# A change to a kernel

A Trainium2 kernel in raw Bass. Each change is traced through the code before it is run; then its result is given, and at the end why.

## The inputs

From the reference program:

~~~python
kernel_name = 'mk_macaron_d2_jaxref_r4_fb6e44'
~~~

The reference program's inputs, by name, type and shape:

~~~text
L0_attn_x: float32 [4, 1024, 256]
L0_attn_W_attn: float32 [768, 256]
L0_attn_W_proj: float32 [256, 256]
L0_ffn_kernel: float32 [256, 256]
L0_ffn_bias: float32 [256]
L0_ffn_a: float32 [256, 16]
L0_ffn_b: float32 [16, 256]
L1_attn_W_qkv: float32 [768, 256]
L1_attn_W_out: float32 [256, 256]
L1_attn_b_out: float32 [256]
L1_ffn_r1_w: float32 [128, 262]
L1_ffn_r1_b: float32 [128]
L1_ffn_r2_w: float32 [32, 128]
L1_ffn_w_up: float32 [32, 1024, 256]
L1_ffn_w_down: float32 [32, 256, 512]
L1_ffn_a_up: float32 [16, 256, 256]
L1_ffn_a_down: float32 [16, 256, 128]
~~~

## The kernel

This version passes the check below. Parts that the changes do not touch are left out, as marked.

~~~python
import collections
import itertools
from contextlib import ExitStack
import concourse.bass as bass
from concourse import mybir
ALU = mybir.AluOpType
ACT = mybir.ActivationFunctionType
F32 = mybir.dt.float32
BF16 = mybir.dt.bfloat16
I32 = mybir.dt.int32
AX_X = mybir.AxisListType.X
RMAX = bass.bass_isa.ReduceOp.max
P = 128
BATCH, SEQ, C = 4, 1024, 256
TOKENS = BATCH * SEQ
TILES = TOKENS // P
CC = C // P
GT = 4
GROUP = GT * P
GROUPS = TILES // GT
LN_EPS = 1e-5
class Shared:
    pass
class Stage:
    def __init__(self, nc, name):
        self.nc, self.name, self.ctx, self.sems = nc, name, ExitStack(), []
    def sb(self, name, shape, dt=F32):
        return self.ctx.enter_context(self.nc.sbuf_tensor(f"{self.name}_{name}", shape, dt))
    def sem(self, name):
        self.sems.append(self.nc.alloc_semaphore(name=f"{self.name}_{name}"))
        return self.sems[-1]
    def close(self):
        self.ctx.close()
        self.nc.clear_and_free_semaphores(self.sems)
        self.nc.all_engine_barrier()
class Chain:
    def __init__(self, eng, sem):
        self.eng, self.sem, self.base, self.n = eng, sem, 0, 0
    def link(self, ins):
        ins.then_inc(self.sem, 1)
        self.n += 1
        self.eng.wait_ge(self.sem, self.base + self.n)
    def enter(self, turn, per):
        self.outer, self.per = self.base + self.n, per
        self.base, self.n = turn * per + self.outer, 0
# ... lines 46 to 120 stand in the diff
    return ins
def mean_and_var(nc, chain, stats, mean, var, tmp):
    m0, m1, v0, v1 = (stats[:, :, i] for i in (1, 4, 2, 5))
    nc.vector.tensor_tensor(mean, m0, m1, ALU.add)
    nc.vector.tensor_tensor(tmp, m0, m1, ALU.subtract)
    chain.link(nc.vector.tensor_tensor(var, v0, v1, ALU.add))
    nc.vector.tensor_scalar(mean, mean, 0.5, None, ALU.mult)
    nc.vector.tensor_scalar(var, var, 1.0 / C, None, ALU.mult)
    chain.link(nc.vector.scalar_tensor_tensor(out=tmp, in0=tmp, scalar=0.25, in1=tmp, op0=ALU.mult, op1=ALU.mult))
    chain.link(nc.vector.tensor_tensor(var, var, tmp, ALU.add))
def layernorm_var(nc, chain, s, made):
    mean_and_var(nc, chain, s.stats, s.mean[:], s.veps[:], s.vtmp[:])
    nc.vector.tensor_scalar(s.veps[:], s.veps[:], LN_EPS, None, ALU.add).then_inc(made, 1)
def rstd_of(nc, s):
    return nc.gpsimd.tensor_tensor(s.rstd[:], s.veps[:], s.mhalf[:], ALU.pow)
def normalize(nc, s, xn, tile0):
    for k in range(GT):
        ins = nc.vector.tensor_scalar(xn[:, k, :], s.x[:, tile0 + k, :], s.mean[:, bass.ds(tile0 + k, 1)],
                                      s.rstd[:, bass.ds(tile0 + k, 1)], ALU.subtract, ALU.mult)
    return ins
def transpose_group(nc, s, bank, xn):
    for c in range(CC):
# ... lines 143 to 232 stand in the diff
    s.stats = nc.alloc_sbuf_tensor("x_stats", [P, TILES, 6], F32)
    s.mean = nc.alloc_sbuf_tensor("mean", [P, TILES], F32)
    s.vtmp = nc.alloc_sbuf_tensor("var_tmp", [P, TILES], F32)
    s.veps = nc.alloc_sbuf_tensor("var_eps", [P, TILES], F32)
    s.rstd = nc.alloc_sbuf_tensor("rstd", [P, TILES], F32)
    s.mhalf = nc.alloc_sbuf_tensor("minus_half", [P, TILES], F32)
    s.ident = nc.alloc_sbuf_tensor("ident", [P, P], F32)
    s.identb = nc.alloc_sbuf_tensor("ident_bf16", [P, P], BF16)
    s.ffn_w = nc.alloc_sbuf_tensor("ffn_w", [P, CC, C], F32)
    s.ffn_bias = nc.alloc_sbuf_tensor("ffn_bias", [P, C], F32)
    s.ps = nc.alloc_psum_tensor("psum", [P, 8, 512], F32)
HEADS, HD = 16, 16
QUAD = 4
QUADS = HEADS // QUAD
BT = SEQ // P
BG = SEQ // GROUP
SETS = SEQ // 2
SC = SETS // P
MASKED = -1e30
# ... lines 252 to 255 left out
class Use:
    def __init__(self, bank, n, per):
        self.bank, self.n, self.per = bank, n, per
    def before(self, turn):
        return turn * self.per[self.bank] + self.n + 1
    def after(self, turn):
        return turn * self.per[self.bank] + self.n + 2
class Banks:
    def __init__(self, st):
        self.full = [st.sem(f"bank{b}_full") for b in range(8)]
        self.taken = [st.sem(f"bank{b}_taken") for b in range(8)]
        self.per = [0] * 8
    def start(self, eng):
        for count in self.full + self.taken:
            eng.sem_inc(count, 1)
    def use(self, bank):
# ... lines 272 to 278 stand in the diff
    o.v_aug = sb("v_aug", [P, BATCH * SC * HEADS * (HD + 1) + HD])
    o.tail_l = sb("tail_l", [P, BATCH, BT, HEADS])
    o.mask_ts = sb("mask_ts", [P, 2, P], BF16)
    o.mask_st = sb("mask_st", [P, 2 * P], BF16)
    o.tail_count = sb("tail_count", [P, BT])
    o.q_first = sb("q_first", [P, QUAD, SEQ], BF16)
    o.k_first = sb("k_first", [P, QUAD, SETS], BF16)
# ... lines 286 to 294 stand in the diff
    return o.v_aug[:, at:at + n].rearrange("p (h d) -> p h d", d=HD + 1)
def load_quad(sp, o, n, k_hat, q_hat, landed):
    b, q = n // QUADS, n % QUADS
    rows = slice(q * QUAD * HD, (q + 1) * QUAD * HD)
    for i, part in enumerate(K_PARTS):
        sp.dma_start(k_hat[i * HD:(i + 1) * HD], o.k_parts[b, part, rows].rearrange("(h d) t -> d h t", d=HD)).then_inc(landed, 16)
    for i, part in enumerate(Q_PARTS):
        sp.dma_start(q_hat[i * HD:(i + 1) * HD], o.q_parts[b, part, rows].rearrange("(h d) t -> d h t", d=HD)).then_inc(landed, 16)
def attention_front(nc, s, o, wqkv_dram):
    st = Stage(nc, "attnf")
    sb, sem = st.sb, st.sem
    w = sb("w", [P, CC, 3 * C])
    wq, wk, wv = (w[:, :, i * C:(i + 1) * C] for i in range(3))
    xn = sb("xn", [P, BT, C])
    xnT = sb("xnT", [P, 2, CC, SEQ])
# ... lines 310 to 313 left out
    q_part = sb("q_part", [P, 2, NPART, CC, SEQ], BF16)
    k_part = sb("k_part", [P, 2, NPART, CC, SETS], BF16)
# ... lines 316 to 324 stand in the diff
    def use():
        return banks.use(next(ring) % 8)
# ... lines 327 to 332 left out
    for b in range(BATCH):
# ... lines 334 to 341 left out
        for k in range(BT // 2):
            u_vt[b, k] = use()
        for f in range(CC):
            u_k[b, f] = use()
# ... lines 346 to 354 stand in the diff
    first_in = sem("first_in")
    with nc.Block(no_gpsimd_drain=True) as block:
        @block.sync
        def _(sp):
            banks.start(sp)
            sp.dma_start(w[:], wqkv_dram.rearrange("(k p) f -> p k f", p=P)).then_inc(w_in, 16)
# ... lines 361 to 376 left out
            for z in range(2):
                sp.wait_ge(q_out[z], 16 * NPART * BATCH // 2)
                sp.wait_ge(k_out[z], 16 * NPART * BATCH // 2)
            sp.wait_ge(vt_out, 16 * BATCH)
            sp.wait_ge(first_in, 16 * (len(K_PARTS) + len(Q_PARTS)))
# ... lines 382 to 423 stand in the diff
                    for c in range(CC):
                        pool.wait_ge(taken[u_T[b, g, c].bank], u_T[b, g, c].after(0))
# ... lines 426 to 432 left out
                chain.link(nc.gpsimd.tensor_tensor(t4[:, :, 2], t4[:, :, 1], x4[:, :, 2], ALU.add))
                nc.gpsimd.tensor_tensor(t4[:, :, 3], t4[:, :, 2], x4[:, :, 3], ALU.add).then_inc(tails_made, 1)
# ... lines 435 to 442 stand in the diff
                        for c in range(CC):
                            v.wait_ge(full[u_T[b - 1, g, c].bank], u_T[b - 1, g, c].after(0))
                for g in range(BG):
                    normalize(nc, s, xn[:, GT * g:GT * g + GT], BT * b + GT * g).then_inc(normed, 1)
            def sets(b):
# ... lines 448 to 467 left out
                nc.vector.tensor_tensor(setT[:, z, :, 3, 63:64], setT[:, z, :, 1, P - 1:P], setT[:, z, :, 3, P - 1:P],
                                        ALU.add).then_inc(sets_made, 1)
# ... lines 470 to 482 left out
            def products(b):
# ... lines 484 to 486 left out
                for g in range(BG):
                    for f in range(CC):
                        u = u_kt[b, g, f]
                        v.wait_ge(full[u.bank], u.after(0))
# ... lines 491 to 500 stand in the diff
                    norm(b + 1)
# ... lines 502 to 507 left out
                nc.vector.tensor_copy(o.tail_l[:, b].rearrange("p t h -> p (t h)"),
                                      s.ps[:, u.bank, 0:BT * HEADS]).then_inc(taken[u.bank], 1)
        @block.tensor
        def _(pe):
            def mm_group(u, pairs):
                pe.wait_ge(taken[u.bank], u.before(0))
# ... lines 514 to 517 left out
            def turn(b):
                for g in range(BG):
                    pe.wait_ge(normed, BG * b + g + 1)
                    for c in range(CC):
                        u = u_T[b, g, c]
                        pe.wait_ge(taken[u.bank], u.before(0))
# ... lines 524 to 527 left out
            def batch(b):
# ... lines 529 to 538 left out
                pe.wait_ge(tails_made, b + 1)
# ... lines 540 to 548 left out
                pe.wait_ge(sets_made, b + 1)
# ... lines 550 to 558 left out
                pe.wait_ge(taken[u.bank], u.before(0))
                for k in range(BT):
# ... lines 561 to 576 stand in the diff
        def _(act):
            def evac(u, out, src, scale=None):
# ... lines 579 to 584 left out
            def turned(b):
                if b >= 2:
                    act.wait_ge(sets_made, b - 1)
                    act.wait_ge(tails_made, b - 1)
                for g in range(BG):
# ... lines 590 to 596 stand in the diff
                    act.wait_ge(q_split, NPART * (b - 1))
# ... lines 598 to 614 left out
                    evac(u_k[b, f], kT[:, f, :], s.ps[:, u_k[b, f].bank, :])
# ... lines 616 to 622 stand in the diff
    sb, sem = st.sb, st.sem
    RQ, NPROB = 5, 8
    NQ = BATCH * QUADS
# ... lines 626 to 628 left out
    top = sb("top", [P, 2, BT, HEADS])
# ... lines 630 to 645 left out
        at = {}
# ... lines 647 to 654 left out
        at = backs()
# ... lines 656 to 674 left out
    banks = Banks(st)
    full, taken = banks.full, banks.taken
    u_a, u_b, u_o, u_m, u_ot, u_ont, u_out, na, nb = {}, {}, {}, {}, {}, {}, {}, 0, 0
# ... lines 678 to 699 left out
    dve, probs_used, m_split, tl_ready, tail_exp, weighted, tailv_made, on_made, ones_made = (
        sem(n) for n in ("dve", "probs_used", "m_split", "tl_ready", "tail_exp", "weighted", "tailv_made", "on_made", "ones_made"))
# ... lines 702 to 705 left out
    with nc.Block(no_gpsimd_drain=True) as block:
        @block.sync
        def _(sp):
# ... lines 709 to 735 left out
        def _(pool):
# ... lines 737 to 753 left out
        def _(v):
# ... lines 755 to 789 left out
            def normal(b, k):
# ... lines 791 to 796 left out
                if n >= 2:
                    before = u_ont[(n - 2) // BT, (n - 2) % BT]
# ... lines 799 to 808 left out
            def update(b, k):
                u = u_out[b, k]
                v.wait_ge(full[u.bank], u.after(0))
                xk = s.x[:, BT * b + k, :]
                nc.vector.tensor_tensor(xk, xk, s.ps[:, u.bank, 0:C], ALU.add).then_inc(taken[u.bank], 1)
                v.wait_ge(taken[u.bank], u.after(0))
                nc.vector.bn_stats(s.stats[:, BT * b + k, :], xk)
# ... lines 816 to 834 left out
        def _(pe):
# ... lines 836 to 985 left out
EXPERTS, INTER, GROUPS_A, A_INTER = 32, 512, 16, 128
CAP = int(1.25 * TOKENS / EXPERTS)
# ... lines 988 to 992 left out
EQ = 4
# ... lines 994 to 1002 left out
COLS = PT * P
# ... lines 1004 to 1008 left out
SIDE, HOTS = 4, 8
# ... lines 1010 to 1012 left out
        self.loaded, self.pool_chain = st.sem("loaded"), st.sem("router_chain")
# ... lines 1014 to 1025 left out
        s, ints, pool_chain = self.s, self.ints, self.pool_chain
        chain = Chain(pool, pool_chain)
        at = 0
        for out, pattern, base, step in ((s.e_down, [[-1, EXPERTS]], EXPERTS, 0),
                                         (s.tile_no, [[1, 2 * TILES]], 0, 0), (s.row_no, [[0, 1]], 1, 1)):
# ... lines 1031 to 1064 left out
def alloc_moe(nc, s):
    sb = nc.alloc_sbuf_tensor
# ... lines 1067 to 1077 left out
    s.half = sb("half", [P, TILES], F32)
# ... lines 1079 to 1084 left out
    s.x_sum = nc.dram_tensor("x_sum", (TOKENS + SPARE, C), F32, kind="Internal").ap()
class Moe:
    def __init__(self, nc, s, name, up_dram, down_dram, aup_dram, adown_dram, out=None):
        self.st = st = Stage(nc, name)
# ... lines 1089 to 1097 left out
        self.w_in = [st.sem(f"w_in{k}") for k in range(EQ)]
# ... lines 1099 to 1102 left out
        st = self.st
# ... lines 1104 to 1110 left out
        self.xg = st.sb("xg", [P, 2, ST_TILES, ROW])
        self.x_in = [[st.sem(f"x_in{q}_{i}") for i in range(len(TWO))] for q in range(2)]
# ... lines 1113 to 1130 left out
    def __init__(self, nc, s, m, half, earlier=None):
        self.nc, self.s, self.m, self.half = nc, s, m, half
        st, name = m.st, f"c{half}_"
        def sb(n, shape, dt=F32):
            return st.sb(name + n, shape, dt)
# ... lines 1136 to 1143 left out
        self.steps, self.level, self.quota, self.one = (sb(n, [P, 1]) for n in ("steps", "level", "quota", "one"))
        self.count, self.base = sb("count", [P, 2]), sb("base", [P, 2])
# ... lines 1146 to 1160 left out
        self.bank, self.score_bank = 4, 6 + half
# ... lines 1162 to 1164 left out
        self.chain = Chain(v, self.dve)
# ... lines 1166 to 1224 left out
        ones = self.one[:].broadcast_to([P, COLS])
# ... lines 1226 to 1251 left out
        shape = [P, HOTS // SIDE, CAP, SIDE]
# ... lines 1253 to 1257 left out
        nc, s, m, chain = self.nc, self.s, self.m, self.chain
# ... lines 1259 to 1272 left out
        first, second = of_pick[:, :, :, 0], of_pick[:, :, :, 1]
        chain.link(nc.vector.scalar_tensor_tensor(out=token[:], in0=held[:, 0], scalar=float(P), in1=held[:, 1],
                                                  op0=ALU.mult, op1=ALU.add))
        chain.link(nc.vector.tensor_scalar(second, of_quad, float(TOKENS), None, ALU.is_gt))
        chain.link(nc.vector.scalar_tensor_tensor(out=of_quad, in0=second, scalar=-float(TOKENS), in1=of_quad,
                                                  op0=ALU.mult, op1=ALU.add))
# ... lines 1279 to 1374 left out
        sb, sem = st.sb, st.sem
        self.xn = sb("r_xn", [P, self.RING, GT, C])
        self.xnT = sb("r_xnT", [P, 2, CC, GROUP])
        self.size = sb("r_size", [P, 2, GT, C])
# ... lines 1379 to 1391 left out
        self.full, self.taken = banks.full, banks.taken
# ... lines 1393 to 1400 left out
    def rstd(self, pool, g):
        s, sl = self.s, slice(GT * g, GT * g + GT)
        pool.wait_ge(self.var_made, g + 1)
        self.nc.gpsimd.tensor_tensor(s.rstd[:, sl], s.veps[:, sl], s.mhalf[:, sl], ALU.pow).then_inc(self.rstd_made, 1)
# ... lines 1405 to 1408 left out
    def var(self, chain, g):
        nc, s, sl = self.nc, self.s, slice(GT * g, GT * g + GT)
        mean_and_var(nc, chain, s.stats[:, sl], s.mean[:, sl], s.veps[:, sl], s.vtmp[:, sl])
        nc.vector.tensor_scalar(s.veps[:, sl], s.veps[:, sl], LN_EPS, None, ALU.add).then_inc(self.var_made, 1)
    def moments(self, v, chain, g):
        nc, s, sl = self.nc, self.s, slice(GT * g, GT * g + GT)
# ... lines 1415 to 1428 left out
        ins = self.nc.vector.tensor_scalar(self.xn[:, g % self.RING, k, :], s.x[:, tile, :], s.mean[:, tile:tile + 1],
                                           s.rstd[:, tile:tile + 1], ALU.subtract, ALU.mult)
# ... lines 1431 to 1506 left out
        for before in (self.u_x[g, 0], self.u_x[g, 1], self.u_s[g]):
# ... lines 1508 to 1527 left out
    st = Stage(nc, name)
    xn = st.sb("xn", [P, 2, GT, C])
    xnT = st.sb("xnT", [P, 2, CC, GROUP])
    shift = st.sb("shift", [P, TILES])
    r = RouterFront(nc, st, s, m)
    sem = st.sem
    all_var, all_rstd, shifted, normed, biased, dve = (sem(n) for n in ("all_var", "all_rstd", "shifted", "normed", "biased", "dve"))
    banks = Banks(st)
    r.bind(banks)
    full, taken = banks.full, banks.taken
# ... lines 1538 to 1542 left out
    u_t, u_m, ring = {}, {}, itertools.count()
# ... lines 1544 to 1550 left out
    with nc.Block(no_gpsimd_drain=True) as block:
        @block.sync
        def _(sp):
            banks.start(sp)
            for g in range(GROUPS):
                r.store(sp, g)
            r.stored(sp)
# ... lines 1558 to 1604 left out
            def turn(g):
                u = u_t[g]
                pe.wait_ge(normed, g + 1)
                pe.wait_ge(taken[u.bank], u.before(0))
                transpose_group(nc, s, u.bank, xn[:, g % 2]).then_inc(full[u.bank], 1)
# ... lines 1610 to 1634 left out
            def norm(g):
                if g >= 2:
                    act.wait_ge(full[u_t[g - 2].bank], u_t[g - 2].after(0))
                for k in range(GT):
                    tile = GT * g + k
                    ins = nc.scalar.activation(xn[:, g % 2, k, :], s.x[:, tile, :], ACT.Identity,
                                               bias=shift[:, tile:tile + 1], scale=s.rstd[:, tile:tile + 1])
                ins.then_inc(normed, 1)
            def copy(g):
                u = u_t[g]
                act.wait_ge(full[u.bank], u.after(0))
                if g >= 2:
                    act.wait_ge(full[u_m[g - 2].bank], u_m[g - 2].after(0))
                nc.scalar.copy(xnT[:, g % 2], s.ps[:, u.bank:u.bank + 2, :]).then_inc(taken[u.bank], 1)
# ... lines 1649 to 1669 left out
    sb, sem = st.sb, st.sem
    prob, (pick1, pick2) = m.prob, m.pick
    first, second = m.choices
    at = list(itertools.accumulate((TILES * EXPERTS, TILES * (ROW - C), 8 * TILES, CAP), initial=0))
# ... lines 1674 to 1677 left out
    dve, shifted, exped, zeroed, second_best, shared, shares_out, cleared, counted = (
        sem(n) for n in ("dve", "shifted", "exped", "zeroed", "second_best", "shared", "shares_out", "cleared", "counted"))
# ... lines 1680 to 1726 left out
        chain = Chain(v, dve)
# ... lines 1728 to 1730 left out
        top, total, best2, exp2, k1, m1, m2 = (col[:, i, :] for i in range(7))
# ... lines 1732 to 1736 left out
        chain.link(nc.vector.scalar_tensor_tensor(out=pick1[:], in0=key[:], scalar=0.0, in1=down, op0=ALU.is_ge, op1=ALU.mult))
# ... lines 1738 to 1740 left out
        chain.link(nc.vector.scalar_tensor_tensor(out=key[:], in0=pick1[:], scalar=MASKED, in1=key[:], op0=ALU.mult, op1=ALU.add))
# ... lines 1742 to 1789 left out
    sb, sem = st.sb, st.sem
    w_up, w_down, a_up, a_down, w_in, a_in = m.w_up, m.w_down, m.a_up, m.a_down, m.w_in, m.a_in
    of_pick, scatter_i, total, x_kept, xg, x_in = m.of_pick, m.scatter_i, m.total, m.x_kept, m.xg, m.x_in
    QE = EQ * CAP
    TURNS = EXPERTS // (2 * EQ)
# ... lines 1795 to 1803 left out
    banks = Banks(st)
    full, taken = banks.full, banks.taken
# ... lines 1806 to 1838 left out
        orders, at = [], 0
# ... lines 1840 to 1856 left out
        def turn(t, last):
            down = [u_down[n].after(t) if isinstance(t, int) else sp.to_reg(u_down[n].after(t)) for n in range(2 * EQ)]
            for n in range(2 * EQ):
                if not (last and n >= EQ):
                    sp.wait_ge(full[u_down[n].bank], down[n])
                    m.load_expert(sp, t * 2 * EQ + n + EQ, n % EQ)
                    if n % 2:
                        m.load_adapter(sp, t * EQ + n // 2 + EQ // 2, n % EQ // 2)
# ... lines 1865 to 2091 left out
    st = Stage(nc, name)
    y = st.sb("y", [P, 2, ST_TILES, C])
    routing, work = route(nc, s, st, m, y[:].rearrange("p q k c -> p (q k c)")), experts(nc, s, st, m, y)
    with nc.Block(no_gpsimd_drain=True) as block:
        @block.sync
        def _(sp):
            routing.sync(sp)
            work.sync(sp)
        @block.gpsimd
        def _(pool):
            routing.gpsimd(pool)
            work.gpsimd(pool)
        @block.tensor
        def _(pe):
            routing.tensor(pe)
            work.tensor(pe)
        @block.scalar
        def _(act):
            routing.scalar(act)
            work.scalar(act)
        @block.vector
        def _(v):
            routing.vector(v)
            work.vector(v)
    st.close()
ATTN_EPS = 1e-6
def linear_router(nc, s, name, m, wqkv_dram, wout_dram, bout_dram):
    st = Stage(nc, name)
    sb, sem = st.sb, st.sem
# ... lines 2121 to 2123 left out
    bias = sb("bias", [P, C])
    xn = sb("xn", [P, BT, C])
    xnT = sb("xnT", [P, CC, SEQ])
# ... lines 2127 to 2134 left out
    banks = Banks(st)
    r.bind(banks)
    full, taken = banks.full, banks.taken
    w_in, var_made, rstd_made, dve, ones_made = (sem(n) for n in ("w_in", "var_made", "rstd_made", "dve", "ones_made"))
    normed, biased, v_made, used = (sem(n) for n in ("normed", "biased", "v_made", "used"))
# ... lines 2140 to 2168 left out
    def use():
        return banks.use(next(ring) % 6)
# ... lines 2171 to 2191 left out
    with nc.Block(no_gpsimd_drain=True) as block:
# ... lines 2193 to 2206 left out
            def rstd(b):
                sl = slice(BT * b, BT * b + BT)
                pool.wait_ge(var_made, b + 1)
                nc.gpsimd.tensor_tensor(s.rstd[:, sl], s.veps[:, sl], s.mhalf[:, sl], ALU.pow).then_inc(rstd_made, 1)
# ... lines 2211 to 2231 left out
        def _(v):
            chain = Chain(v, dve)
            def stats(b):
                for g in range(BG * b, BG * b + BG):
                    v.wait_ge(x_in[g], 16)
                    ins = tile_stats(nc, s, GT * g)
                chain.link(ins)
                sl = slice(BT * b, BT * b + BT)
                mean_and_var(nc, chain, s.stats[:, sl], s.mean[:, sl], s.veps[:, sl], s.vtmp[:, sl])
                nc.vector.tensor_scalar(s.veps[:, sl], s.veps[:, sl], LN_EPS, None, ALU.add).then_inc(var_made, 1)
            def norm(b, g):
                if g == 0:
                    v.wait_ge(rstd_made, b + 1)
                normalize(nc, s, xn[:, g * GT:(g + 1) * GT], b * BT + g * GT).then_inc(normed, 1)
# ... lines 2246 to 2258 left out
            def update(b, k):
# ... lines 2260 to 2317 left out
        def _(pe):
# ... lines 2319 to 2323 left out
            def turn(b, g):
# ... lines 2325 to 2412 left out
        def _(act):
# ... lines 2414 to 2471 left out
            r.take(act, r1)
    st.close()
# ... lines 2474 to 2483 stand in the diff
    ffn_router(nc, s, "ffn2", m)
# ... lines 2485 to 2524 left out
~~~

## The check

Each version is built for the chip and then run in the instruction-level simulator with its race detector on. The run must end, and the outputs must be finite and agree with the reference within bounds. A version can fail by a data race, a semaphore race, a deadlock, NaN or inf, wrong values, a read of memory that it has not written, or a refusal by the build. The simulator fills memory that was never written with NaN and refuses most reads of bytes that still belong to an earlier tile.

## Change 1, to the kernel above

~~~diff
--- before.py
+++ after.py
@@ -46,75 +46,6 @@
     def leave(self, turns):
         assert self.n == self.per, (self.n, self.per)
         self.base, self.n = self.outer + turns * self.per, 0
-def setup(nc, s, w_dram, b_dram, a_dram, lora_b_dram, x_dram):
-    st = Stage(nc, "setup")
-    sb, sem = st.sb, st.sem
-    RANK = a_dram.shape[0]
-    w = sb("w", [P, CC, C])
-    amax = sb("amax", [P, 2])
-    rscale = sb("rscale", [P, 1])
-    scale = sb("scale", [P, 1])
-    q = sb("q", [P, CC, C])
-    aT = sb("aT", [RANK, C])
-    lb = sb("lb", [RANK, C])
-    bias_raw = sb("bias_raw", [P, C])
-    w_in, lora_in = sem("w_in"), sem("lora_in")
-    x_in = [sem(f"x_in{g}") for g in range(GROUPS)]
-    zeroed, ident_made = sem("zeroed"), sem("ident_made")
-    amax_made, amax_all = sem("amax_made"), sem("amax_all")
-    lora_done, dve, ident_bf = sem("lora_done"), sem("dve"), sem("ident_bf")
-    x_view = x_dram.rearrange("(g k p) c -> g p k c", k=GT, p=P)
-    with nc.Block(no_gpsimd_drain=True) as block:
-        @block.sync
-        def _(sp):
-            sp.dma_start(w[:], w_dram.rearrange("(k p) f -> p k f", p=P)).then_inc(w_in, 16)
-            sp.dma_start(aT[:], a_dram).then_inc(lora_in, 16)
-            sp.dma_start(lb[:], lora_b_dram).then_inc(lora_in, 16)
-            sp.dma_start(bias_raw[:], b_dram.rearrange("(o c) -> o c", o=1).broadcast_to([P, C])).then_inc(lora_in, 16)
-            for g in range(GROUPS):
-                sp.dma_start(s.x[:, GT * g:GT * g + GT, :], x_view[g]).then_inc(x_in[g], 16)
-        @block.gpsimd
-        def _(pool):
-            nc.gpsimd.memset(s.mhalf[:], -0.5)
-            nc.gpsimd.memset(s.ident[:], 0.0).then_inc(zeroed, 1)
-            pool.wait_ge(zeroed, 1)
-            nc.gpsimd.affine_select(out=s.ident[:], in_=s.ident[:], compare_op=ALU.not_equal, fill=1.0,
-                                    base=0, pattern=[[-1, P]], channel_multiplier=1).then_inc(ident_made, 1)
-            pool.wait_ge(amax_made, 1)
-            nc.gpsimd.partition_all_reduce(amax[:, 1:2], amax[:, 0:1], P, RMAX).then_inc(amax_all, 1)
-        @block.tensor
-        def _(pe):
-            pe.wait_ge(lora_in, 48)
-            for k in range(CC):
-                mm = nc.tensor.matmul(s.ps[:, 0, k * C:(k + 1) * C], aT[:, k * P:(k + 1) * P], lb[:],
-                                      start=True, stop=True)
-            mm.then_inc(lora_done, 1)
-        @block.vector
-        def _(v):
-            chain = Chain(v, dve)
-            v.wait_ge(w_in, 16)
-            nc.vector.tensor_reduce(amax[:, 0:1], w[:].rearrange("p k f -> p (k f)"), AX_X, ALU.max,
-                                    apply_absolute_value=True).then_inc(amax_made, 1)
-            v.wait_ge(ident_made, 1)
-            nc.vector.tensor_copy(s.identb[:], s.ident[:]).then_inc(ident_bf, 1)
-            for g in range(GROUPS):
-                v.wait_ge(x_in[g], 16)
-                tile_stats(nc, s, GT * g)
-            v.wait_ge(amax_all, 1)
-            chain.link(nc.vector.tensor_scalar(scale[:], amax[:, 1:2], 1.0 / 7.0, None, ALU.mult))
-            chain.link(nc.vector.reciprocal(rscale[:], scale[:]))
-            chain.link(nc.vector.tensor_scalar(q[:], w[:], rscale[:, 0:1], None, ALU.mult))
-            big = 1.5 * 2.0 ** 23
-            chain.link(nc.vector.tensor_scalar(q[:], q[:], big, -big, ALU.add, ALU.add))
-            chain.link(nc.vector.tensor_scalar(q[:], q[:], -8.0, 7.0, ALU.max, ALU.min))
-            chain.link(nc.vector.tensor_scalar(q[:], q[:], scale[:, 0:1], None, ALU.mult))
-            v.wait_ge(lora_done, 1)
-            chain.link(nc.vector.tensor_tensor(q[:].rearrange("p k f -> p (k f)"),
-                                               q[:].rearrange("p k f -> p (k f)"), s.ps[:, 0, :], ALU.add))
-            nc.vector.tensor_scalar(s.ffn_w[:], q[:], 0.5, None, ALU.mult)
-            v.wait_ge(lora_in, 48)
-            nc.vector.tensor_scalar(s.ffn_bias[:], bias_raw[:], 0.5, None, ALU.mult)
-    st.close()
 def tile_stats(nc, s, tile0):
     for k in range(GT):
         ins = nc.vector.bn_stats(s.stats[:, tile0 + k, :], s.x[:, tile0 + k, :])
@@ -143,90 +74,234 @@
         for k in range(GT):
             ins = nc.tensor.transpose(s.ps[:, bank + c, k * P:(k + 1) * P], xn[:, k, c * P:(c + 1) * P], s.ident[:])
     return ins
-def ffn(nc, s, name):
-    st = Stage(nc, name)
-    xn = st.sb("xn", [P, 2, GT, C])
-    xnT = st.sb("xnT", [P, 2, CC, GROUP])
-    sem = st.sem
-    rstd_made, normed, biased, turned, copied = (sem(n) for n in ("rstd", "normed", "biased", "turned", "copied"))
-    multiplied, updated, dve, var_made = (sem(n) for n in ("multiplied", "updated", "dve", "var_made"))
-    TURNS = GROUPS // 2
+def first_ffn(nc, s, o, w_dram, b_dram, a_dram, lora_b_dram, x_dram):
+    st = Stage(nc, "ffn1")
+    sb, sem = st.sb, st.sem
+    RANK = a_dram.shape[0]
+    PAIR = 2 * GT
+    w, q = sb("w", [P, CC, C]), sb("q", [P, CC, C])
+    aT, lb = sb("aT", [RANK, C]), sb("lb", [RANK, C])
+    bias_raw = sb("bias_raw", [P, C])
+    amax, top, top_row = sb("amax", [P, 1]), sb("top", [1, 1]), sb("top_row", [1, P])
+    scale, rscale = sb("scale", [P, 1]), sb("rscale", [P, 1])
+    one_row = sb("one_row", [1, P])
+    mask_f = sb("mask_f", [P, 2 * P])
+    xn = sb("xn", [P, 2, GT, C])
+    xnT = sb("xnT", [P, 2, CC, GROUP])
+    shift = sb("shift", [P, TILES])
+    w_in, lora_in, bias_in = sem("w_in"), sem("lora_in"), sem("bias_in")
+    x_in = [sem(f"x_in{g}") for g in range(GROUPS)]
+    (zeroed, ident_made, ones_made, amax_made, amax_turned, top_made, top_turned, lora_done, w_made, bias_made, mask_made,
+     mask_turned, mask_taken, pool_chain, const_made, dve, var_made, rstd_made, shifted, normed) = (sem(n) for n in (
+         "zeroed", "ident_made", "ones_made", "amax_made", "amax_turned", "top_made", "top_turned", "lora_done", "w_made",
+         "bias_made", "mask_made", "mask_turned", "mask_taken", "pool_chain", "const_made", "dve", "var_made", "rstd_made", "shifted", "normed"))
+    x_view = x_dram.rearrange("(g k p) c -> g p k c", k=GT, p=P)
+    banks = Banks(st)
+    full, taken = banks.full, banks.taken
+    u_t, u_m = {}, {}
+    for g in range(GROUPS):
+        u_t[g] = banks.use(2 * (g % 2))
+        u_m[g] = banks.use(4 + 2 * (g % 2))
+    LORA, SMALL = 6, 7
+    VARS = list(range(GROUPS // 2)) * 2
     with nc.Block(no_gpsimd_drain=True) as block:
+        @block.sync
+        def _(sp):
+            sp.dma_start(w[:], w_dram.rearrange("(k p) f -> p k f", p=P)).then_inc(w_in, 16)
+            sp.dma_start(aT[:], a_dram).then_inc(lora_in, 16)
+            sp.dma_start(lb[:], lora_b_dram).then_inc(lora_in, 16)
+            sp.dma_start(s.x[:, 0:GT, :], x_view[0]).then_inc(x_in[0], 16)
+            banks.start(sp)
+            for g in range(1, GROUPS):
+                sp.dma_start(s.x[:, GT * g:GT * g + GT, :], x_view[g]).then_inc(x_in[g], 16)
+                if g == 1:
+                    sp.dma_start(bias_raw[:], b_dram.rearrange("(o c) -> o c", o=1).broadcast_to([P, C])).then_inc(bias_in, 16)
         @block.gpsimd
         def _(pool):
-            pool.wait_ge(var_made, 1)
-            rstd_of(nc, s).then_inc(rstd_made, 1)
-            with pool.Fori(0, TURNS) as i:
-                for b in range(2):
-                    pool.wait_ge(normed, 2 * i + b + 1)
-                    xg = s.x[:, bass.ds((2 * i + b) * GT, GT), :]
-                    nc.gpsimd.tensor_tensor(xg, xg, s.ffn_bias[:].rearrange("p (o c) -> p o c", o=1)
-                                            .broadcast_to([P, GT, C]), ALU.add).then_inc(biased, 1)
+            chain = Chain(pool, pool_chain)
+            nc.gpsimd.memset(s.mhalf[:], -0.5)
+            nc.gpsimd.memset(one_row[:], 1.0).then_inc(ones_made, 1)
+            nc.gpsimd.memset(s.ident[:], 0.0).then_inc(zeroed, 1)
+            pool.wait_ge(zeroed, 1)
+            nc.gpsimd.affine_select(out=s.ident[:], in_=s.ident[:], compare_op=ALU.not_equal, fill=1.0,
+                                    base=0, pattern=[[-1, P]], channel_multiplier=1).then_inc(ident_made, 1)
+            chain.link(nc.gpsimd.memset(mask_f[:], 0.0))
+            for level in range(7):
+                n, size, at = 64 >> level, 4 << level, P - (P >> level)
+                for half in range(2):
+                    v = mask_f[:, half * P + at:half * P + at + n]
+                    chain.link(nc.gpsimd.affine_select(out=v, in_=v, compare_op=ALU.is_ge, fill=MASKED,
+                                                       base=half * P - size + 1, pattern=[[-size, n]],
+                                                       channel_multiplier=1))
+            for half in range(2):
+                v = mask_f[:, half * P + P - 1:half * P + P]
+                nc.gpsimd.affine_select(out=v, in_=v, compare_op=ALU.is_ge, fill=MASKED, base=half * P - 2 * P + 1,
+                                        pattern=[[0, 1]], channel_multiplier=1).then_inc(mask_made, 1)
+                pool.wait_ge(mask_made, half + 1)
+            chain.link(nc.gpsimd.memset(o.row_keep[:], 1.0))
+            chain.link(nc.gpsimd.memset(o.tail_count[:], 1.0))
+            chain.link(nc.gpsimd.memset(o.head_sum[:], 1.0))
+            chain.link(nc.gpsimd.affine_select(out=o.row_keep[:, 0:1], in_=o.row_keep[:, 0:1], compare_op=ALU.is_ge,
+                                               fill=0.0, base=P - 2, pattern=[[0, 1]], channel_multiplier=-1))
+            chain.link(nc.gpsimd.affine_select(out=o.tail_count[:, BT - 1:BT], in_=o.tail_count[:, BT - 1:BT],
+                                               compare_op=ALU.is_ge, fill=2.0, base=P - 2, pattern=[[0, 1]],
+                                               channel_multiplier=-1))
+            chain.link(nc.gpsimd.affine_select(out=o.head_sum[:], in_=o.head_sum[:], compare_op=ALU.is_ge, fill=0.0,
+                                               base=0, pattern=[[-HD, HEADS // CC]], channel_multiplier=1))
+            chain.link(nc.gpsimd.affine_select(out=o.head_sum[:], in_=o.head_sum[:], compare_op=ALU.is_ge, fill=0.0,
+                                               base=HD - 1, pattern=[[HD, HEADS // CC]], channel_multiplier=-1))
+            end = BATCH * SC * HEADS * (HD + 1)
+            nc.gpsimd.memset(o.v_aug[:, end:end + HD], 0.0)
+            for b in range(BATCH):
+                for j in range(SC):
+                    ones = nc.gpsimd.tensor_copy(values_of(o, b, j)[:, :, HD:HD + 1],
+                                                 o.row_keep[:, j % 2:j % 2 + 1].rearrange("p (o n) -> p o n", o=1)
+                                                 .broadcast_to([P, HEADS, 1]))
+            ones.then_inc(const_made, 1)
+            pool.wait_ge(const_made, 1)
+            def rstd(p, n):
+                sl = slice(PAIR * p, PAIR * p + PAIR)
+                pool.wait_ge(var_made, n)
+                nc.gpsimd.tensor_tensor(s.rstd[:, sl], s.veps[:, sl], s.mhalf[:, sl], ALU.pow).then_inc(rstd_made, 1)
+            for n, p in enumerate(VARS):
+                rstd(p, n + 1)
         @block.vector
         def _(v):
-            def norm(g, b, used):
-                if used is not None:
-                    v.wait_ge(turned, used)
-                normalize(nc, s, xn[:, b], g * GT).then_inc(normed, 1)
-            def update(g, b):
-                v.wait_ge(multiplied, g + 1)
-                v.wait_ge(biased, g + 1)
-                xg = s.x[:, bass.ds(g * GT, GT), :]
-                nc.vector.tensor_tensor(
-                    xg, xg, s.ps[:, 4 + 2 * b:6 + 2 * b, :].rearrange("p a (h c) -> p (a h) c", c=C), ALU.add).then_inc(updated, 1)
-                v.wait_ge(updated, g + 1)
-                tile_stats(nc, s, g * GT)
-            layernorm_var(nc, Chain(v, dve), s, var_made)
-            v.wait_ge(rstd_made, 1)
-            norm(0, 0, None)
-            norm(1, 1, None)
-            with v.Fori(0, TURNS - 1) as i:
-                for b in range(2):
-                    norm(2 * i + b + 2, b, 2 * i + b + 1)
-                    update(2 * i + b, b)
-            for b in range(2):
-                update(2 * (TURNS - 1) + b, b)
+            chain = Chain(v, dve)
+            def stats(g):
+                v.wait_ge(x_in[g], 16)
+                return tile_stats(nc, s, GT * g)
+            def var(p):
+                sl = slice(PAIR * p, PAIR * p + PAIR)
+                mean_and_var(nc, chain, s.stats[:, sl], s.mean[:, sl], s.veps[:, sl], s.vtmp[:, sl])
+                nc.vector.tensor_scalar(s.veps[:, sl], s.veps[:, sl], LN_EPS, None, ALU.add).then_inc(var_made, 1)
+            def shifts(p):
+                sl = slice(PAIR * p, PAIR * p + PAIR)
+                v.wait_ge(rstd_made, VARS.index(p) + 1)
+                nc.vector.scalar_tensor_tensor(out=shift[:, sl], in0=s.mean[:, sl], scalar=-1.0, in1=s.rstd[:, sl], op0=ALU.mult,
+                                               op1=ALU.mult).then_inc(shifted, 1)
+            def update(g):
+                u = u_m[g]
+                v.wait_ge(full[u.bank], u.after(0))
+                xg = s.x[:, GT * g:GT * g + GT, :]
+                nc.vector.tensor_tensor(xg, xg, s.ps[:, u.bank:u.bank + 2, :].rearrange("p a (h c) -> p (a h) c", c=C),
+                                        ALU.add).then_inc(taken[u.bank], 1)
+                v.wait_ge(taken[u.bank], u.after(0))
+                return tile_stats(nc, s, GT * g)
+            v.wait_ge(w_in, 16)
+            nc.vector.tensor_reduce(amax[:], w[:].rearrange("p k f -> p (k f)"), AX_X, ALU.max,
+                                    apply_absolute_value=True).then_inc(amax_made, 1)
+            v.wait_ge(ident_made, 1)
+            nc.vector.tensor_copy(s.identb[:], s.ident[:])
+            v.wait_ge(amax_turned, 1)
+            chain.link(nc.vector.tensor_reduce(top[:], s.ps[0:1, SMALL, 0:P], AX_X, ALU.max))
+            nc.vector.tensor_copy(top_row[:], top[:].broadcast_to([1, P])).then_inc(top_made, 1)
+            v.wait_ge(top_turned, 1)
+            chain.link(nc.vector.tensor_scalar(scale[:], s.ps[:, SMALL, P:P + 1], 1.0 / 7.0, None, ALU.mult))
+            chain.link(nc.vector.reciprocal(rscale[:], scale[:]))
+            chain.link(nc.vector.tensor_scalar(q[:], w[:], rscale[:, 0:1], None, ALU.mult))
+            big = 1.5 * 2.0 ** 23
+            chain.link(nc.vector.tensor_scalar(q[:], q[:], big, -big, ALU.add, ALU.add))
+            chain.link(nc.vector.tensor_scalar(q[:], q[:], -8.0, 7.0, ALU.max, ALU.min))
+            chain.link(nc.vector.tensor_scalar(q[:], q[:], scale[:, 0:1], None, ALU.mult))
+            v.wait_ge(lora_done, 1)
+            chain.link(nc.vector.tensor_tensor(q[:].rearrange("p k f -> p (k f)"),
+                                               q[:].rearrange("p k f -> p (k f)"), s.ps[:, LORA, :], ALU.add))
+            nc.vector.tensor_scalar(s.ffn_w[:], q[:], 0.5, None, ALU.mult).then_inc(w_made, 1)
+            stats(0)
+            chain.link(stats(1))
+            var(0)
+            v.wait_ge(bias_in, 16)
+            nc.vector.tensor_scalar(s.ffn_bias[:], bias_raw[:], 0.5, None, ALU.mult).then_inc(bias_made, 1)
+            v.wait_ge(mask_made, 2)
+            nc.vector.tensor_copy(o.mask_ts[:].rearrange("p h t -> p (h t)"), mask_f[:])
+            for p in range(1, GROUPS // 2):
+                stats(2 * p)
+                ins = stats(2 * p + 1)
+                if p == 1:
+                    v.wait_ge(mask_turned, 1)
+                    ins = nc.vector.tensor_copy(o.mask_st[:], s.ps[:, SMALL, 2 * P:4 * P]).then_inc(mask_taken, 1)
+                    shifts(0)
+                    ins = None
+                if ins is None:
+                    v.wait_ge(shifted, p)
+                else:
+                    chain.link(ins)
+                    shifts(p - 1)
+                var(p)
+            update(0)
+            shifts(GROUPS // 2 - 1)
+            for g in range(1, GROUPS):
+                ins = update(g)
+                if g % 2:
+                    chain.link(ins)
+                    var(g // 2)
         @block.tensor
         def _(pe):
-            def turn(g, b, first=False):
+            def turn(g):
+                u = u_t[g]
                 pe.wait_ge(normed, g + 1)
-                if not first:
-                    pe.wait_ge(copied, g - 1)
-                transpose_group(nc, s, 2 * b, xn[:, b]).then_inc(turned, 1)
-            def multiply(g, b, first=False):
-                pe.wait_ge(copied, g + 1)
-                if not first:
-                    pe.wait_ge(updated, g - 1)
+                pe.wait_ge(taken[u.bank], u.before(0))
+                transpose_group(nc, s, u.bank, xn[:, g % 2]).then_inc(full[u.bank], 1)
+            def multiply(g):
+                u = u_m[g]
+                pe.wait_ge(taken[u_t[g].bank], u_t[g].after(0))
+                pe.wait_ge(taken[u.bank], u.before(0))
                 for k in range(GT):
+                    out = s.ps[:, u.bank + k // 2, (k % 2) * C:(k % 2 + 1) * C]
+                    nc.tensor.matmul(out, one_row[:], s.ffn_bias[0:1, :], start=True, stop=False)
                     for c in range(CC):
-                        mm = nc.tensor.matmul(s.ps[:, 4 + 2 * b + k // 2, (k % 2) * C:(k % 2 + 1) * C],
-                                              xnT[:, b, c, k * P:(k + 1) * P], s.ffn_w[:, c, :],
-                                              start=(c == 0), stop=(c == CC - 1))
-                mm.then_inc(multiplied, 1)
-            turn(0, 0, True)
-            turn(1, 1, True)
-            multiply(0, 0, True)
-            turn(2, 0)
-            multiply(1, 1, True)
-            turn(3, 1)
-            with pe.Fori(1, TURNS - 1) as i:
-                for b in range(2):
-                    multiply(2 * i + b, b)
-                    turn(2 * i + b + 2, b)
-            for b in range(2):
-                multiply(2 * (TURNS - 1) + b, b)
+                        mm = nc.tensor.matmul(out, xnT[:, g % 2, c, k * P:(k + 1) * P], s.ffn_w[:, c, :],
+                                              start=False, stop=(c == CC - 1))
+                mm.then_inc(full[u.bank], 1)
+            pe.wait_ge(ident_made, 1)
+            pe.wait_ge(amax_made, 1)
+            nc.tensor.transpose(s.ps[0:1, SMALL, 0:P], amax[:], s.ident[:]).then_inc(amax_turned, 1)
+            pe.wait_ge(top_made, 1)
+            nc.tensor.transpose(s.ps[:, SMALL, P:P + 1], top_row[:], s.ident[0:1, 0:1]).then_inc(top_turned, 1)
+            pe.wait_ge(lora_in, 32)
+            for k in range(CC):
+                mm = nc.tensor.matmul(s.ps[:, LORA, k * C:(k + 1) * C], aT[:, k * P:(k + 1) * P], lb[:], start=True, stop=True)
+            mm.then_inc(lora_done, 1)
+            pe.wait_ge(mask_made, 2)
+            for half in range(2):
+                ins = nc.tensor.transpose(s.ps[:, SMALL, (2 + half) * P:(3 + half) * P], mask_f[:, half * P:(half + 1) * P], s.ident[:])
+            ins.then_inc(mask_turned, 1)
+            turn(0)
+            turn(1)
+            pe.wait_ge(ones_made, 1)
+            pe.wait_ge(bias_made, 1)
+            pe.wait_ge(w_made, 1)
+            for g in range(GROUPS):
+                if g == 1:
+                    pe.wait_ge(mask_taken, 1)
+                multiply(g)
+                if g + 2 < GROUPS:
+                    turn(g + 2)
         @block.scalar
         def _(act):
-            def copy(g, b, first=False):
-                act.wait_ge(turned, g + 1)
-                if not first:
-                    act.wait_ge(multiplied, g - 1)
-                nc.scalar.copy(xnT[:, b], s.ps[:, 2 * b:2 * b + 2, :]).then_inc(copied, 1)
-            copy(0, 0, True)
-            copy(1, 1, True)
-            with act.Fori(1, TURNS) as i:
-                for b in range(2):
-                    copy(2 * i + b, b)
+            def norm(g):
+                if g % 2 == 0:
+                    act.wait_ge(shifted, g // 2 + 1)
+                if g >= 2:
+                    act.wait_ge(full[u_t[g - 2].bank], u_t[g - 2].after(0))
+                for k in range(GT):
+                    tile = GT * g + k
+                    ins = nc.scalar.activation(xn[:, g % 2, k, :], s.x[:, tile, :], ACT.Identity,
+                                               bias=shift[:, tile:tile + 1], scale=s.rstd[:, tile:tile + 1])
+                ins.then_inc(normed, 1)
+            def copy(g):
+                u = u_t[g]
+                act.wait_ge(full[u.bank], u.after(0))
+                if g >= 2:
+                    act.wait_ge(full[u_m[g - 2].bank], u_m[g - 2].after(0))
+                nc.scalar.copy(xnT[:, g % 2], s.ps[:, u.bank:u.bank + 2, :]).then_inc(taken[u.bank], 1)
+            norm(0)
+            norm(1)
+            for g in range(GROUPS):
+                copy(g)
+                if g + 2 < GROUPS:
+                    norm(g + 2)
     st.close()
 def alloc_shared(nc, s):
     s.x = nc.alloc_sbuf_tensor("x_res", [P, TILES, C], F32)
@@ -272,7 +347,11 @@
         u = Use(bank, self.per[bank], self.per)
         self.per[bank] += 1
         return u
-def attention(nc, s, wqkv_dram, wproj_dram, router_drams):
+def attention(nc, s, o, wqkv_dram, wproj_dram, router_drams):
+    attention_front(nc, s, o, wqkv_dram)
+    attention_main(nc, s, o, wproj_dram, router_drams)
+    o.st.close()
+def alloc_attention(nc):
     o = Shared()
     o.st = Stage(nc, "attn")
     sb = o.st.sb
@@ -286,9 +365,9 @@
     o.q_parts = nc.dram_tensor("q_parts", (BATCH, NPART, C, SEQ), BF16, kind="Internal").ap()
     o.k_parts = nc.dram_tensor("k_parts", (BATCH, NPART, C, SETS), BF16, kind="Internal").ap()
     o.v_tails = nc.dram_tensor("v_tails", (BATCH, P, BT, C), F32, kind="Internal").ap()
-    attention_front(nc, s, o, wqkv_dram)
-    attention_main(nc, s, o, wproj_dram, router_drams)
-    o.st.close()
+    o.row_keep = sb("row_keep", [P, 2])
+    o.head_sum = sb("head_sum", [P, HEADS // CC])
+    return o
 def values_of(o, b, j):
     n = HEADS * (HD + 1)
     at = (b * SC + j) * n
@@ -316,9 +395,6 @@
     res = sb("res", [P, CC, SEQ])
     prod = sb("prod", [P, CC, SEQ])
     v_tail = sb("v_tail", [P, BT, C])
-    mask_f = prod[:, 0, 0:2 * P]
-    row_keep = sb("row_keep", [P, 2])
-    head_sum = sb("head_sum", [P, HEADS // CC])
     banks = Banks(st)
     full, taken = banks.full, banks.taken
     ring = iter(range(10 ** 6))
@@ -346,9 +422,8 @@
         for j in range(SC):
             u_v[b, j] = use()
         u_tl[b] = use()
-    w_in, var_made, rstd_made, dve, pool_chain = (sem(n) for n in ("w_in", "var_made", "rstd_made", "dve", "pool_chain"))
-    const_made, normed, tails_made, sets_made = (sem(n) for n in ("const_made", "normed", "tails_made", "sets_made"))
-    mask_made, maskb_made, mask_turned, mask_taken = (sem(n) for n in ("mask_made", "maskb_made", "mask_turned", "mask_taken"))
+    w_in, dve, pool_chain, normed, tails_made, sets_made = (
+        sem(n) for n in ("w_in", "dve", "pool_chain", "normed", "tails_made", "sets_made"))
     q_split, k_split, vt_out = (sem(n) for n in ("q_split", "k_split", "vt_out"))
     q_out = [sem(f"q_out{z}") for z in range(2)]
     k_out = [sem(f"k_out{z}") for z in range(2)]
@@ -382,42 +457,6 @@
         @block.gpsimd
         def _(pool):
             chain = Chain(pool, pool_chain)
-            pool.wait_ge(var_made, 1)
-            rstd_of(nc, s).then_inc(rstd_made, 1)
-            chain.link(nc.gpsimd.memset(mask_f[:], 0.0))
-            for level in range(7):
-                n, size, at = 64 >> level, 4 << level, P - (P >> level)
-                for half in range(2):
-                    v = mask_f[:, half * P + at:half * P + at + n]
-                    chain.link(nc.gpsimd.affine_select(out=v, in_=v, compare_op=ALU.is_ge, fill=MASKED,
-                                                       base=half * P - size + 1, pattern=[[-size, n]],
-                                                       channel_multiplier=1))
-            for half in range(2):
-                v = mask_f[:, half * P + P - 1:half * P + P]
-                nc.gpsimd.affine_select(out=v, in_=v, compare_op=ALU.is_ge, fill=MASKED, base=half * P - 2 * P + 1,
-                                        pattern=[[0, 1]], channel_multiplier=1).then_inc(mask_made, 1)
-                pool.wait_ge(mask_made, half + 1)
-            chain.link(nc.gpsimd.memset(row_keep[:], 1.0))
-            chain.link(nc.gpsimd.memset(o.tail_count[:], 1.0))
-            chain.link(nc.gpsimd.memset(head_sum[:], 1.0))
-            chain.link(nc.gpsimd.affine_select(out=row_keep[:, 0:1], in_=row_keep[:, 0:1], compare_op=ALU.is_ge,
-                                               fill=0.0, base=P - 2, pattern=[[0, 1]], channel_multiplier=-1))
-            chain.link(nc.gpsimd.affine_select(out=o.tail_count[:, BT - 1:BT], in_=o.tail_count[:, BT - 1:BT],
-                                               compare_op=ALU.is_ge, fill=2.0, base=P - 2, pattern=[[0, 1]],
-                                               channel_multiplier=-1))
-            chain.link(nc.gpsimd.affine_select(out=head_sum[:], in_=head_sum[:], compare_op=ALU.is_ge, fill=0.0,
-                                               base=0, pattern=[[-HD, HEADS // CC]], channel_multiplier=1))
-            chain.link(nc.gpsimd.affine_select(out=head_sum[:], in_=head_sum[:], compare_op=ALU.is_ge, fill=0.0,
-                                               base=HD - 1, pattern=[[HD, HEADS // CC]], channel_multiplier=-1))
-            end = BATCH * SC * HEADS * (HD + 1)
-            nc.gpsimd.memset(o.v_aug[:, end:end + HD], 0.0)
-            for b in range(BATCH):
-                for j in range(SC):
-                    ones = nc.gpsimd.tensor_copy(values_of(o, b, j)[:, :, HD:HD + 1],
-                                                 row_keep[:, j % 2:j % 2 + 1].rearrange("p (o n) -> p o n", o=1)
-                                                 .broadcast_to([P, HEADS, 1]))
-            ones.then_inc(const_made, 1)
-            pool.wait_ge(const_made, 1)
             for b in range(BATCH):
                 z = b % 2
                 for g in range(BG):
@@ -435,8 +474,6 @@
         @block.vector
         def _(v):
             chain = Chain(v, dve)
-            layernorm_var(nc, chain, s, var_made)
-            v.wait_ge(rstd_made, 1)
             def norm(b):
                 if b >= 1:
                     for g in range(BG):
@@ -491,10 +528,6 @@
                         nc.vector.tensor_tensor(prod[:, f, g * GROUP:(g + 1) * GROUP], s.ps[:, u.bank, :],
                                                 qT[:, z, f, g * GROUP:(g + 1) * GROUP], ALU.mult).then_inc(taken[u.bank], 1)
             norm(0)
-            v.wait_ge(mask_made, 2)
-            nc.vector.tensor_copy(o.mask_ts[:].rearrange("p h t -> p (h t)"), mask_f[:]).then_inc(maskb_made, 1)
-            v.wait_ge(mask_turned, 1)
-            nc.vector.tensor_copy(o.mask_st[:], s.ps[:, 7, 0:2 * P]).then_inc(mask_taken, 1)
             for b in range(BATCH):
                 z = b % 2
                 if b + 1 < BATCH:
@@ -561,16 +594,10 @@
                     for f in range(CC):
                         at = k * HEADS + f * (HEADS // CC)
                         ins = nc.tensor.matmul(s.ps[:, u.bank, at:at + HEADS // CC], prod[:, f, k * P:(k + 1) * P],
-                                               head_sum[:], start=True, stop=True)
+                                               o.head_sum[:], start=True, stop=True)
                 ins.then_inc(full[u.bank], 1)
+            turn(0)
             pe.wait_ge(w_in, 16)
-            turn(0)
-            pe.wait_ge(mask_made, 2)
-            for half in range(2):
-                ins = nc.tensor.transpose(s.ps[:, 7, half * P:(half + 1) * P], mask_f[:, half * P:(half + 1) * P], s.ident[:])
-            ins.then_inc(mask_turned, 1)
-            pe.wait_ge(mask_taken, 1)
-            pe.wait_ge(const_made, 1)
             for b in range(BATCH):
                 batch(b)
         @block.scalar
@@ -590,7 +617,6 @@
                     for c in range(CC):
                         evac(u_T[b, g, c], xnT[:, b % 2, c, g * GROUP:(g + 1) * GROUP], s.ps[:, u_T[b, g, c].bank, :])
             turned(0)
-            act.wait_ge(const_made, 1)
             for b in range(BATCH):
                 z = b % 2
                 if b >= 2:
@@ -616,7 +642,7 @@
                 for j in range(SC):
                     u = u_v[b, j]
                     evac(u, values_of(o, b, j)[:, :, 0:HD], s.ps[:, u.bank, 0:C].rearrange("p (h d) -> p h d", d=HD),
-                         row_keep[:, j % 2:j % 2 + 1])
+                         o.row_keep[:, j % 2:j % 2 + 1])
     st.close()
 def attention_main(nc, s, o, wproj_dram, router_drams):
     st = Stage(nc, "attnm")
@@ -2474,10 +2500,10 @@
 def macaron(nc, t, out):
     s = Shared()
     alloc_shared(nc, s)
-    setup(nc, s, t["ffn_w"], t["ffn_b"], t["lora_aT"], t["lora_b"], t["x"])
-    ffn(nc, s, "ffn1")
     alloc_moe(nc, s)
-    attention(nc, s, t["attn_wqkv"], t["attn_wproj"],
+    o = alloc_attention(nc)
+    first_ffn(nc, s, o, t["ffn_w"], t["ffn_b"], t["lora_aT"], t["lora_b"], t["x"])
+    attention(nc, s, o, t["attn_wqkv"], t["attn_wproj"],
               (t["router_w1"], t["router_w1_stats"], t["router_w1_mean"], t["router_b1"], t["router_w2"]))
     weights = t["expert_up"], t["expert_down"], t["adapter_up"], t["adapter_down"]
     m = Moe(nc, s, "moe1", *weights)
~~~

### Trace

1. Hunks in order.
   - `setup` is removed: it loaded x, made `mhalf`, `ident`, `identb`, `ffn_w` and `ffn_bias`, and ran `tile_stats` on all groups.
   - `ffn` becomes `first_ffn`: new tiles, `Banks`, banks 0-3 for `u_t`, 4-7 for `u_m`, LORA bank 6, SMALL bank 7. The attention masks and constants are built here.
   - `attention` is split; `alloc_attention` adds `row_keep` and `head_sum` to `o`.
   - `attention_front` loses the mask code, `layernorm_var`, the rstd step, and the `const_made` and mask waits.
   - `macaron` allocates moe and attention tiles before `first_ffn`.

2. Bank counters. `banks.start(sp)` increments every `full` and `taken` to 1. `before(0)` is n+1 and `after(0)` is n+2. `u_t[g]` uses bank 0 or 2 with n = g//2, `u_m[g]` bank 4 or 6 with n = g//2. Each use increments `full` once and `taken` once on that bank. For g=0, `taken[0] >= 1` holds after start, and `turn(0)` then makes `full[0]` 2, which is `after(0)`. The counts fit.

3. Can an engine increment race with start? `turn(0)` waits on `taken[0] >= 1`, which comes from sp, but its own increment is on `full[0]`. In `start`, sp increments all `full` first and `taken` afterwards, in the order `self.full + self.taken`, on one engine. A `taken` value of 1 therefore follows all the `full` increments. Closed.

4. GpSimd. `mhalf`, `one_row`, and `ident` are written. `zeroed` guards the affine_select, and `ident_made` follows. Who orders the read of `mhalf` in `rstd`? The chain links after it wait for later instructions, and the memset precedes many waited instructions on the same queue. Each core starts an instruction only after its share of the previous one, and `mhalf` is read on the same partitions. The same pattern in `setup` was followed by a block end, so the simulator's view matters: `ones_made` and `zeroed` increments come from later instructions on the same engine, and waiting on a later completion covers the earlier memset, since the queue is strict FIFO. Closed by `pool.wait_ge(zeroed, 1)`.

5. `o.v_aug[:, end:end+HD]` memset has no increment; `ones.then_inc(const_made, 1)` and its wait come later. The 16 tensor_copies write disjoint columns HD of each head. `row_keep` was chained. `close()` then ends the stage with an all-engine barrier after the wait. Attention reads come afterwards, so removing `const_made` there closes.

6. Does pool reach `rstd` without a cycle? Its waits before it are `zeroed`, its own chain, `mask_made` and `const_made`, all its own. Then `var_made >= 1`. No cycle through Pool.

7. `VARS` is [0,1,2,3,0,1,2,3], since GROUPS = 32/4 = 8. `rstd(p, n+1)` runs eight times. The vector engine makes `var` four times in the loading phase (p=0, then 1, 2, 3) and four times after updates (g=1,3,5,7 giving 0,1,2,3). The order matches.
   - WAR on rstd: the second-round `rstd(0)` overwrites `s.rstd[:, 0:8]`. Readers are `norm(0)` and `norm(1)` on Activation and `shifts(0)` on vector. `var(0)` second round follows `update(1)`, which waits `full[6]` of `u_m[1]`, hence `multiply(1)`, `copy(1)`, `turn(1)`, `normed >= 2`. Ordered. `shifts(0)` ran earlier on vector, and its completion gates `shifted`, hence `norm(0)`. Closed for p=0; p=3 likewise through `update(7)`.
   - `veps` WAR: `var(0)` second round writes veps columns 0:8 after Pool's `rstd(0)` read, ordered via `rstd_made` waited in `shifts(0)`. Pool's first `rstd(3)` read is ordered by the wait inside `shifts(3)`, before the updates' vars.
   - `s.mean[:, 0:8]`, overwritten in the second round: in the first round `shifts(0)` reads it, on the same engine and completed before `norm`.

8. WAR on `s.x`: `update(g)` writes `xg` in place. `norm(g)` reads are finished before `full[u_m[g]]`. The first `stats(g)` on vector read x and wrote `s.stats`; second `tile_stats` overwrites stats after the first `var`, same engine, chained. `update(0)` runs before `shifts(3)`: `full[4]` for `multiply(0)`.

9. Does that deadlock? `multiply(0)` needs `copy(0)`, `bias_made`, `w_made` and `ones_made`. `norm(0)` needs `shifted >= 1`, from `shifts(0)` at p=1. That comes after `v.wait_ge(mask_turned, 1)`, and pe reaches the mask transposes after `lora_done` and `mask_made >= 2`, before `turn(0)`. No cycle. `multiply(1)` needs `mask_taken`, made before `shifts(0)`. `turn(2)` needs `normed >= 3`, so `shifted >= 2` from `shifts(1)` at p=2; later, `turn(6)` needs `shifts(3)`, which follows `update(0)`. `update(0)` needs only `multiply(0)`. Fine.
   `multiply(6)` before `turn` of 8 does not exist. `multiply(2)` needs `taken[4] >= 2` from `update(0)`. `multiply(3)` needs `update(1)`, after `shifts(3)`, whose wait is `rstd_made >= 4`, met by first-round `rstd(3)`. Closed.

10. Value of `shifted`: p=1 takes the branch `ins = None`, with `v.wait_ge(shifted, 1)` for `shifts(0)`. This also covers the bn_stats before it. For p=2, `chain.link(ins)` then `shifts(1)`, then `var(2)`. `shifts(1)` reads mean columns 8:16, written by `var(1)` and chain-waited in `mean_and_var`. `var(1)`'s mean scaling precedes two later links. Closed.

11. LORA bank 6 and SMALL bank 7 against `u_m[1]`, which occupies banks 6 and 7 (`4 + 2*(g%2)` = 6, two banks). `multiply(1)` waits `mask_taken`. The LORA read on vector is chain-linked before `w_made`, on which pe waits. Top and scale reads precede too. Does `taken[6]` cover bank 7? `update(1)` reads both under one count. Closed.
    - SMALL bank collisions: pe writes `amax_turned`, vector reads, pe writes P:P+1 after `top_made`, vector reads `scale` after `top_turned`. Then pe proceeds to LORA in bank 6, while vector reads bank 7: different banks. Next, pe writes mask transposes to SMALL columns 2P:4P after only `lora_done`'s issue and `mask_made >= 2`. Is the vector's read of `s.ps[:, SMALL, P:P + 1]` ordered before that? Nothing in pe's waits after `top_turned` follows from the vector's scale read: `lora_in` and `mask_made` come from sp and Pool. The two accesses lie in one bank and in the same quadrants.

12. Is it really unordered? The vector's read waits `top_turned`, incremented by the second transpose. pe next waits `lora_in >= 32`, runs two matmuls, then `mask_made >= 2`, an increment by Pool after 1 + 14 + 2 chained instructions. Pool's mask chain has no wait on vector. So no semaphore path runs from the scale read to the mask transposes. The Trainium skill's PSUM page says two engines on one bank and quadrant collide whatever the columns. In bytes the columns are disjoint: P:P+1 against 2P:4P.
    - Similar: vector's LORA read is bank 6, while pe's mask writes are bank 7. No conflict.
    - Does timing separate them? The scale read follows `top_turned` at once, while pe first runs two fp32 matmuls of 256 columns. If `mask_made` is already 2, the transposes come perhaps hundreds of ns later. Pool's chain of about 17 small ops starts at once, whereas `amax_made` needs the w DMA of 256 KiB (about 2 µs or more) and a 512-element reduce. So the overlap is possible but not certain. A detector based on bytes would see disjoint columns; one by bank needs happens-before, which is missing here.

13. Accumulation bits. The mask transposes are fp32 and start a group in bank 7; earlier contents were already read or are unrelated. In `multiply`, `start=True` on the ones matmul for k, closing before k+1, even with two groups per bank sequential: the second group's clearing leaves the first's data. Fine. Bias operands are both on partition 0 with K=1: `one_row[:]` [1,128] and `s.ffn_bias[0:1, :]`. Legal. The transpose of `top_row` [1,P] with identity [1,1] gives [P,1]: fine.

14. Old `turned` WAR: `norm(g)` waits `full[u_t[g-2]]`, `copy(g)` waits `full[u_m[g-2]]`. Correct. `shift` columns are written once each. For `norm` reading x, `shifted` follows `stats`, which waited x_in. Closed.

15. Attention front. `norm(0)` now reads `s.mean` and `s.rstd` from `first_ffn`; Pool's final `rstd(3)` completes before the end barrier provided engines drain. `no_gpsimd_drain=True` skips Pool's drain, and the last rstd ops have `rstd_made` increments to 8, but vector waits at most 4. `st.close()` then clears `rstd_made`, and attention's vector `normalize` reads `s.rstd` with no wait of its own.

16. Does something close it? In the second round no instruction waits for `rstd_made >= 5..8`. The removed code had `v.wait_ge(rstd_made, 1)` there. Elsewhere `ffn_router` and others let vector or Activation wait on rstd. But the removed `setup` and `ffn` left their own last vector ops, such as `tile_stats` in the last `update`, without increments, relying on the block end; that is a drained engine. For Pool, `ffn`'s last `biased` was waited by vector. `setup`'s `amax_all` was waited. Old front's Pool ends were consumed too (`tails_made` by pe). The new stage is the first whose last Pool instruction has no waiter, and the block is opened without Pool's drain.

17. Weighing. Step 15 holds on every schedule: vector waits for at most 4 of Pool's eight `rstd_made` increments. Which is met first? The clear precedes the attention read. Step 12's bank overlap comes earlier in time but depends on timing. Since `var_made` reaches 8 at the very end, the final pow on Pool may still be running as vector leaves the block. The forecast is failure, with the semaphore race ahead of the data race.

Verdict before the run: it fails with a semaphore race (chance of passing: 40 in 100).

### Result

The version failed with a data race.

~~~text
PsumBankConflict: PSUM bank conflict (core 0): PE WRITE(psum) and the earlier DVE READ(psum) both use PSUM bank 7, partitions 0-31, and nothing orders them: the earlier instruction is DVE instruction #5 and engine PE is only synchronized with DVE instructions through #4.
Prior Instruction I-216 : DVE TensorScalarPtr wait:S[ffn1_top_turned]>=1 out=[dt.float32@ffn1_scale_set:[[1, 128], [1, 1]]] in=[dt.float32@psum_set+3712:[[4096, 128], [1, 1]], 0.14285714285714285] op0=AluOpType.mult reverse0=False op1=AluOpType.bypass reverse1=False apply_transpose=False is_tensor_scalar_addr=False is_scalar_tensor_tensor=False is_tensor_tensor_scan=False negate_second_output=False  update:S[ffn1_dve]++1
Current Instruction I-449 :  PE Matmult wait:S[ffn1_mask_made]>=2 out=[dt.float32@psum_set+3840:[[4096, 128], [1, 128]]] in=[dt.float32@ident_set:[[128, 128], [1, 128]], dt.float32@ffn1_mask_f_set:[[256, 128], [1, 128]]] start_tensor_calc=True stop_tensor_calc=True is_transpose=True tile_size=(128, 128) tile_position=(0, 0) 
~~~

## Trying a fix

Steps 11 and 12 found it: I-216, DVE #5, reads scale from bank 7, and I-449 writes the masks there after `ffn1_mask_made` only. PE must wait for the second `dve` link. Step 15's unwaited last `rstd_made` increments are closed beside it, by a final count of eight.

~~~diff
--- before.py
+++ after.py
@@ -237,4 +237,5 @@
                     chain.link(ins)
                     var(g // 2)
+            v.wait_ge(rstd_made, len(VARS))
         @block.tensor
         def _(pe):
@@ -265,4 +266,5 @@
             mm.then_inc(lora_done, 1)
             pe.wait_ge(mask_made, 2)
+            pe.wait_ge(dve, 2)
             for half in range(2):
                 ins = nc.tensor.transpose(s.ps[:, SMALL, (2 + half) * P:(3 + half) * P], mask_f[:, half * P:(half + 1) * P], s.ident[:])
~~~

The `top` reduce is link 1 and the scale read link 2, so `dve >= 2` orders the read before the transposes. Later `dve` increments follow the chain's own waits and cannot race with it. The read needs only `top_turned`, issued earlier by PE, so no cycle arises. Pool raises `rstd_made` eight times from eight `var_made` counts, so the final wait ends. The remaining risk is a hidden fault in the moved attention parts. Chance of passing: 83 in 100.

The patched version passed the check.

The run confirms that `pe.wait_ge(dve, 2)` closes the bank 7 pair and that neither new wait deadlocks; the patched version was not run on a chip. That hunk cures the fault and gives up only the overlap of the mask transposes with the `scale` read. The wait could also stand before the LORA matmuls. The `rstd_made` hunk was never run alone, so its need is not proven; it makes DVE wait for Pool's last pow.

## Why change 1 failed

The deciding rule is in the failing run's message and in the Trainium skill's PSUM page: two engines on one bank and quadrant must be ordered, even at disjoint columns. A chip is exposed too: the page measures collisions with wrong reads when such accesses overlap, though timing decides whether they do. The old kernel got the global maximum with `partition_all_reduce` in SBUF, and its mask transposes ran in a later stage after `setup` closed.

The trace in hindsight. Steps 11 and 12 found the exact pair and the missing path. Step 17 misranked it: "Step 12's bank overlap comes earlier in time but depends on timing". The bank rule asks for ordering, and step 12 had shown that none exists, so the fault was reportable whatever the durations. It also stands early in the stage, before anything at the stage's end.

Steps 15 to 17 then called a stage-end fault certain: "Step 15 holds on every schedule". It is true that `v.wait_ge(rstd_made, VARS.index(p) + 1)` reaches at most 4 while Pool makes 8 increments. But that the block's end leaves Pool's last instruction unordered was inferred from the name `no_gpsimd_drain=True` and never shown. The patched version waits for all eight, and the failing run stopped earlier in the stage, so no run shown decides whether those increments were a fault. That suspicion deserved less weight than step 12's complete chain of printed waits.

To carry over. When a reduction moves from Pool in SBUF to PE transposes in PSUM, list every access by another engine, read or write, to the shared bank and quadrants, and find the waits, direct or through other engines, that order each against every PE write there, whatever the columns. Rank a pair whose waits are all printed above one that rests on what a block's end is supposed not to do.
